# A change to a kernel

A Trainium2 kernel in raw Bass. Each change is traced through the code before it is run; then its result is given, and at the end why.

## The inputs

From the reference program:

~~~python
kernel_name = 'mk_xattn_ffn_d2_seqx_r4_f1dec4'
~~~

The reference program's inputs, by name, type and shape:

~~~text
x: float32 [4, 512, 512]
ctx_1024: float32 [4, 512, 256]
L0_xattn_Wq: float32 [128, 256]
L0_xattn_bq: float32 [128]
L0_xattn_Wk: float32 [128, 256]
L0_xattn_bk: float32 [128]
L0_ffn_gate_cp: float32 [8134]
L0_ffn_up_cp: float32 [8134]
L0_ffn_down_cp: float32 [8134]
L1_xattn_in_proj_w: float32 [512, 256]
L1_xattn_conv_w: float32 [512, 1, 4]
L1_xattn_conv_b: float32 [512]
L1_xattn_x_proj_w: float32 [48, 512]
L1_xattn_dt_proj_w: float32 [512, 16]
L1_xattn_dt_proj_b: float32 [512]
L1_xattn_A_log: float32 [512, 16]
L1_xattn_D: float32 [512]
L1_ffn_gate_kernel: float32 [512, 32]
L1_ffn_gate_proj: float32 [32, 512, 192]
L1_ffn_up_proj: float32 [32, 512, 192]
L1_ffn_down_proj: float32 [32, 192, 512]
~~~

## The kernel

This version passes the check below. Parts that the changes do not touch are left out, as marked.

~~~python
from contextlib import ExitStack
import numpy as np
import concourse.bass as bass
from concourse import mybir
ds = bass.ds
F32 = mybir.dt.float32
F32R = mybir.dt.float32r
F16 = mybir.dt.float16
U8, I32, U32 = mybir.dt.uint8, mybir.dt.int32, mybir.dt.uint32
ALU = mybir.AluOpType
ACT = mybir.ActivationFunctionType
AX = mybir.AxisListType.X
P = 128
NB, L, D = 4, 512, 512
DC = 256
KC = D // P
LT = L // P
NT = NB * LT
DK = 128
DI, NS, R, TAPS = 512, 16, 16, 4
INTER = 2048
NE, M, TOPK = 32, 192, 8
EPS = 1e-5
# ... lines 24 to 28 left out
NSEL = 3 * 2 * KC * 4
ROW = D + NE + 1
GUW, MR = 2 * M, M - P
UNROLL = 8
HALF = UNROLL // 2
AHEAD = UNROLL - 2
NTILE = -(-(NB * L * TOPK // P + NE - 1) // UNROLL) * UNROLL
NMETA = NTILE + UNROLL
NSTEP = NMETA + 2
PADS = 4
# ... lines 39 to 50 left out
def spline_constants():
# ... lines 52 to 70 left out
    powers = np.zeros((3, KC, 2, 4, KC, 2, P), np.float32)
    y = np.arange(P) * r
    for c in range(KC):
        for ab in range(2):
            for p in range(4):
# ... lines 76 to 78 left out
                powers[0, c, ab, p, c, ab] = high
                powers[1, c, ab, p, c, ab] = full - high
                powers[2, c, ab, p, c, ab] = high
    second = (i.reshape(-1, P) != ia[:, None]).T.astype(np.uint8)
    by_gate = second.reshape(P, NG, GW, KC).transpose(1, 0, 3, 2).reshape(NG, P, KC * GW)
# ... lines 84 to 89 stand in the diff
        return nc.dram_tensor(name, shape, F32).ap()
    dt_d, dtu_d, y0_d, y1_d = (dram(n, (NB, P, KC, L)) for n in ("dt_d", "dtu_d", "y0_d", "y1_d"))
    bc_d = dram("bc_d", (NB, 2 * NS, L))
    rows_d = dram("rows_d", (NB * L + PADS * P, ROW))
    coef_d = dram("coef_d", (NSEL, 3, INTER))
    with ctx:
        X = ctx.enter_context(nc.sbuf_tensor("X", [P, NT, D], F32))
# ... lines 97 to 117 stand in the diff
    def sem(name):
        return s.enter_context(nc.semaphore(f"{block_name}_{name}"))
    return sb, sem
def block_a(nc, a, X, ident, negA, kept, bank, powers, first_coef, words, coef_d, dt_d, dtu_d, y0_d, bc_d, passed):
    with ExitStack() as s:
        sb, sem = mem(nc, s, "A")
        ctxT = sb("ctxT", [P, 2, L])
        wqT, wkT = sb("wqT", [P, 2, DK]), sb("wkT", [P, 2, DK])
        bq, bk = sb("bq", [P, 1]), sb("bk", [P, 1])
        inwT = sb("inwT", [P, 2, DI])
        convw, convb = sb("convw", [P, KC, TAPS]), sb("convb", [P, KC])
        xpT = sb("xpT", [P, KC, XP])
        dpT, dpb, Dp = sb("dpT", [XD, DI], F32R), sb("dpb", [P, KC]), sb("Dp", [P, KC])
        alog = sb("alog", [P, KC, NS])
        st, mv, rstd, shift = sb("st", [P, 2 * LT, 6]), sb("mv", [P, 2 * LT, 2]), sb("rstd", [P, 4]), sb("shift", [P, 4])
        warm = sb("warm", [P, 1])
        xn, XT = sb("xn", [P, LT, D]), sb("XT", [P, KC, L])
        att, attT = sb("att", [P, LT, L]), sb("attT", [P, KC, L])
        nmax, rsum, rinv = sb("nmax", [P, 4]), sb("rsum", [P, 4]), sb("rinv", [P, 4])
        qT, kT = sb("qT", [P, L]), sb("kT", [P, L])
        conv, u = sb("conv", [P, KC, L]), sb("u", [P, KC, L])
        xdbl, xbc = sb("xdbl", [XD, L], F32R), sb("xbc", [XP, L])
        pos, ex, one, ln = (sb(n, [P, KC, L]) for n in ("pos", "ex", "one", "ln"))
        dtv, dtu, du = (sb(n, [P, KC, L]) for n in ("dtv", "dtu", "du"))
        taps, table, select = sb("taps", [P, 3, INTER]), sb("table", [P, INTER]), sb("select", [P, NSEL])
        coef = sb("coef", [NSEL, 3, L], F32R)
        raw_dp, raw_pw = pos[0:XD, 0, :], dtu[0:NSEL, :, :].rearrange("p k l -> p (k l)")[:, 0:KC * 2 * P].rearrange("p (k h n) -> p k h n", k=KC, h=2)
        LOW = slice(2 * NSEL // 3, NSEL)
        ld_r, r_done, c_ps, c_hi, c_lo, coef_out = (sem(n) for n in ("ld_r", "r_done", "c_ps", "c_hi", "c_lo", "coef_out"))
        ld_in, ld_first, ld_x, ld_qk, ld_w, ld_ctx = (sem(n) for n in ("ld_in", "ld_first", "ld_x", "ld_qk", "ld_w", "ld_ctx"))
        qk_ps, qk_sb = sem("qk_ps"), sem("qk_sb")
        in_ps, conv_seed, conv_step, conv_done, u_done = (sem(n) for n in ("in_ps", "conv_seed", "conv_step", "conv_done", "u_done"))
        ln_step, ln_root, xn_done, xT_ps, xT_sb = (sem(n) for n in ("ln_step", "ln_root", "xn_done", "xT_ps", "xT_sb"))
        e_ps, row_max, att_exp, att_inv, att_done = (sem(n) for n in ("e_ps", "row_max", "att_exp", "att_inv", "att_done"))
        aT_ps, aT_act, aT_dve, o_ps, x1_done = (sem(n) for n in ("aT_ps", "aT_act", "aT_dve", "o_ps", "x1_done"))
        xd_ps, xd_hi, xd_lo, xd_sb, dt_ps, dt_abs, dt_pos = (sem(n) for n in ("xd_ps", "xd_hi", "xd_lo", "xd_sb", "dt_ps", "dt_abs", "dt_pos"))
        sp_exp, sp_one, sp_ln, sp_fix, dt_done = (sem(n) for n in ("sp_exp", "sp_one", "sp_ln", "sp_fix", "dt_done"))
        dtu_done, du_done, stored, negA_exp = (sem(n) for n in ("dtu_done", "du_done", "stored", "negA_exp"))
# ... lines 156 to 158 left out
        def _(sp):
            def load_ctx(b):
                sp.dma_start(ctxT[:, :, :], a["ctxT"][b]).then_inc(ld_ctx, 16)
            def load_x(b, loaded):
                sp.dma_start(X[:, b * LT:(b + 1) * LT, :], a["x"][b].rearrange("(t p) n -> p t n", p=P)).then_inc(loaded, 16)
# ... lines 164 to 174 left out
            for b in range(NB):
# ... lines 176 to 179 left out
                for wait, dst, src in ((xd_sb, bc_d[b], xbc[XD:XP, :]),
# ... lines 181 to 185 left out
                sp.dma_start(coef_d[:, :, b * L:(b + 1) * L], coef[:, :, :].bitcast(F32)).then_inc(coef_out, 16)
                sp.wait_ge(dtu_done, b + 1)
                sp.dma_start(dtu_d[b], dtu[:, :, :]).then_inc(stored, 16)
                if b == 1:
                    sp.wait_ge(coef_out, 16 * 2)
                    sp.dma_start(first_coef[:, :].bitcast(F32).rearrange("r (t w) -> r t w", t=2), coef_d[:, 0:2, 0:GW]).then_inc(ld_w, 16)
                    sp.dma_start(words[:, :], a["masks"][0]).then_inc(ld_w, 16)
# ... lines 193 to 258 left out
        def _(act):
            def prepare(function):
                act.activation(warm[:, :], convb[:, 0:1], function, scale=0.0)
            def root(b):
                act.wait_ge(ln_step, b * 5 + 3)
                act.activation(rstd[:, :], rstd[:, :], ACT.Sqrt).then_inc(ln_root, 1)
            def root_kept():
                act.wait_ge(ln_step, NB * 5 + 3)
                act.activation(kept[:, 0, 0:2 * LT], kept[:, 0, 0:2 * LT], ACT.Sqrt).then_inc(ln_root, 1)
            def normal(b):
# ... lines 269 to 271 left out
                for t in range(LT):
                    act.activation(xn[:, t, :], X[:, b * LT + t, :], ACT.Identity, bias=shift[:, t:t + 1], scale=rstd[:, t:t + 1]).then_inc(xn_done, 1)
            def silu(b, e):
                act.wait_ge(conv_done, b * 4 + e + 1)
                act.activation(u[:, e, :], conv[:, e, :], ACT.Silu, bias=convb[:, e:e + 1]).then_inc(u_done, 1)
            def turned(b, k):
                act.wait_ge(xT_ps, b * 4 + k + 1)
                act.activation(XT[:, k, :], bank[(6 + k) % 8][:, :], ACT.Copy).then_inc(xT_sb, 1)
            act.wait_ge(ld_in, 16 * 3)
            prepare(ACT.Sqrt)
            for b in range(NB):
                for e in range(KC):
# ... lines 284 to 287 left out
                    act.activation(conv[:, e, :], bank[2 + e][:, :], ACT.Copy, scale=convw[:, e, TAPS - 1:TAPS]).then_inc(conv_seed, 1)
# ... lines 289 to 292 left out
                act.activation(qT[:, :], bank[0][:, :], ACT.Identity, bias=bq[:, 0:1]).then_inc(qk_sb, 1)
# ... lines 294 to 298 left out
                act.activation(kT[:, :], bank[1][:, :], ACT.Identity, bias=bk[:, 0:1]).then_inc(qk_sb, 1)
# ... lines 300 to 340 left out
                for n in range(3):
                    act.wait_ge(c_ps, b * 3 + n + 1)
                    act.activation(coef[:, n, :], bank[2 + n][0:NSEL, :], ACT.Copy).then_inc(c_hi, 1)
# ... lines 344 to 350 left out
        def _(v):
            def ln_sums(b):
# ... lines 353 to 356 left out
                v.sem_inc(passed)
# ... lines 358 to 361 left out
                v.tensor_scalar(rstd[:, :], mv[:, 0:LT, 1], EPS, None, ALU.add).then_inc(ln_step, 1)
            def ln_scale(b):
                v.wait_ge(ln_root, b + 1)
                v.reciprocal(rstd[:, :], rstd[:, :]).then_inc(ln_step, 1)
                v.wait_ge(ln_step, b * 5 + 4)
                v.scalar_tensor_tensor(out=shift[:, :], in0=mv[:, 0:LT, 0], scalar=-1.0, in1=rstd[:, :], op0=ALU.mult, op1=ALU.mult).then_inc(ln_step, 1)
# ... lines 368 to 371 left out
            def kept_variance():
                v.wait_ge(ln_step, NB * 5 + 1)
                v.sem_inc(passed)
# ... lines 375 to 378 left out
                v.tensor_scalar(kept[:, 0, 0:2 * LT], mv[:, :, 1], EPS, None, ALU.add).then_inc(ln_step, 1)
            def kept_scale():
                v.wait_ge(ln_root, NB + 1)
                v.reciprocal(kept[:, 0, 0:2 * LT], kept[:, 0, 0:2 * LT]).then_inc(ln_step, 1)
# ... lines 383 to 385 left out
            for b in range(NB):
# ... lines 387 to 421 left out
                for m in range(4):
                    v.tensor_scalar(att[:, m, :], att[:, m, :], rinv[:, m:m + 1], None, ALU.mult).then_inc(att_done, 1)
# ... lines 424 to 429 left out
                for k in range(2, 4):
                    v.wait_ge(aT_ps, b * 4 + k + 1)
                    v.tensor_copy(attT[:, k, :], bank[2 + k][:, :]).then_inc(aT_dve, 1)
# ... lines 433 to 448 left out
                for n in range(3):
                    v.wait_ge(c_hi, b * 3 + n + 1)
                    v.tensor_tensor(coef[LOW, n, :], bank[2 + n][LOW, :], coef[LOW, n, :], ALU.subtract).then_inc(c_lo, 1)
                for t in range(LT):
# ... lines 453 to 456 left out
                    v.tensor_tensor(X[:, b * LT + t, :], bank[O_BANK[t]][:, :], X[:, b * LT + t, :], ALU.add).then_inc(x1_done, 1)
            kept_scale()
        @block.gpsimd
        def _(g):
# ... lines 461 to 466 left out
            g.dma_start(raw_pw[:, :, :, :], a["powers"]).then_inc(ld_r, 16)
# ... lines 468 to 483 left out
def ln_statistics(v, X, st, mv, rstd, stats, root, n):
    for t in range(NT):
        i = v.bn_stats(st[:, t, :], X[:, t, :])
    i.then_inc(stats, 1)
    v.wait_ge(stats, 4 * n + 1)
    for t in range(NT):
        i = v.bn_aggr(mv[:, t, :], st[:, t, :])
    i.then_inc(stats, 1)
    v.wait_ge(stats, 4 * n + 2)
    v.tensor_scalar(rstd[:, :], mv[:, :, 1], EPS, None, ALU.add).then_inc(stats, 1)
    v.wait_ge(root, n + 1)
    v.reciprocal(rstd[:, :], rstd[:, :]).then_inc(stats, 1)
    v.wait_ge(stats, 4 * n + 4)
def ln_root(act, rstd, stats, root, n):
    act.wait_ge(stats, 4 * n + 3)
    act.activation(rstd[:, :], rstd[:, :], ACT.Sqrt).then_inc(root, 1)
# ... lines 500 to 506 stand in the diff
        Yb, dA = [bank[4], bank[5]], [bank[6], bank[7]]
        Wg, Wu = ([[sb(f"W{n}_{h}{i}", [P, KC, GW], F32R) for h in ("hi", "lo")] for i in range(2)] for n in ("g", "u"))
        Wd = [sb(f"Wd{i}", [P, 2, D]) for i in range(2)]
        msk = words[:, :].bitcast(U8)
        NI, NBC, NR, NDU = 3, 3, 4, KC + 1
# ... lines 512 to 514 left out
        xn = [Wd[1][:, i, :] for i in range(2)]
        spare = dtu[:, NDU - 1, :]
        st, mv = (spare[:, n:n + w].rearrange("p (t s) -> p t s", t=NT) for n, w in ((0, 6 * NT), (6 * NT, 2 * NT)))
        rstd, shift = (spare[:, n * NT:(n + 1) * NT] for n in (8, 9))
        first_down = Wg[1][0][0:NSEL, 0:2, :].rearrange("p c i -> p (c i)")
        REST = range(2 * LT, NT)
        E = sb("E", [P, NR, KC, L])
        ld_bc = [sem(f"ld_bc{i}") for i in range(NBC)]
        ld_dtv = [sem(f"ld_dtv{c}") for c in range(KC)]
        ld_dtu, ld_msk, ld_coef = (sem(n) for n in ("ld_dtu", "ld_msk", "ld_coef"))
        a_ps, b_ps, sil_done, blended, first_done, used, y_ps, add_done = (
            sem(n) for n in ("a_ps", "b_ps", "sil_done", "blended", "first_done", "used", "y_ps", "add_done"))
        dA_done, dbu_done, s_done, prod_done = (sem(n) for n in ("dA_done", "dbu_done", "s_done", "prod_done"))
        last_done = sem("last_done")
        acc_done = [sem(f"acc_done{i}") for i in range(2)]
        stats, root, xn_done, tr, hT_first, hT_done = (sem(n) for n in ("stats", "root", "xn_done", "tr", "hT_first", "hT_done"))
        block = s.enter_context(nc.Block())
        NU = 6
        NJ = 8
# ... lines 534 to 537 left out
        for b in range(NB):
            for j in range(NJ):
                jobs.append(("gate_up", NJ * b + j, 0, 0))
                for pos in range(2):
                    if (j, pos) in unit_at and (b < NB - 1 or j < 4):
                        buf, unit = unit_at[(j, pos)]
                        jobs.append(("unit", NJ * b + j, pos, 2 * b + (1 if buf else 2)))
                jobs.append(("gate_up", NJ * b + j, 1, 0))
        unit_job = {(jj, pos): (n, g) for n, (kind, jj, pos, g) in enumerate(jobs) if kind == "unit" and n >= NU}
        chunk_job = {(jj, pos): n for n, (kind, jj, pos, g) in enumerate(jobs) if kind == "gate_up"}
# ... lines 548 to 550 left out
        def pair(n):
            return (n % 3 if n < NU else n % 2)
        def first_bank(n):
# ... lines 554 to 559 stand in the diff
        def units_ahead(n):
            return sum(kind == "unit" for kind, jj, pos, g in jobs[:n])
        def blends_ahead(n):
            return sum(kind == "unit" and (unit_of(jj, pos) if m >= NU else pos) < 4 for m, (kind, jj, pos, g) in enumerate(jobs[:n]))
        def unit_of(jj, pos):
            return unit_at[(jj % NJ, pos)][1]
# ... lines 566 to 582 left out
        def _(sp):
            def load_dtv(c):
                sp.dma_start(dtv[:, c, :], dt_d[0, :, c, :]).then_inc(ld_dtv[c], 16)
            def load_dtu(b, c):
                sp.dma_start(dtu[:, held_at(b, c), :], dtu_d[b, :, c, :]).then_inc(ld_dtu, 16)
            def load_gate_up(g):
                sp.dma_start(coef[:, :].bitcast(F32).rearrange("r (t w) -> r t w", t=2), coef_d[:, 0:2, g * GW:(g + 1) * GW]).then_inc(ld_coef, 16)
            def load_masks(g):
                sp.dma_start(words[:, :], a["masks"][g]).then_inc(ld_msk, 16)
# ... lines 592 to 607 left out
            sp.dma_start(first_down.bitcast(F32), coef_d[:, 2, 0:D]).then_inc(ld_coef, 16)
# ... lines 609 to 615 left out
            for op in range(NBC, 2 * STEPS):
# ... lines 617 to 623 left out
                if drives and n == 8 and b < NB - 1:
                    if b == 0:
                        sp.wait_ge(xn_done, NT)
                    load_dtu(b + 1, 0)
                group = s // 8 + 1
                if not drives and n % 8 == 0 and group < 2 * NB:
                    units = NU if s == 0 else unit_job[(s // 2 - 1, 1)][0] + 1
# ... lines 631 to 636 stand in the diff
                if n >= 3:
                    pe.wait_ge(used, n - 2 if n < NU + 2 else n - 1)
            def weights(n, unit, g):
# ... lines 640 to 642 left out
                for ab, ps, done in ((0, first_bank(n), a_ps), (1, second_bank(n), b_ps)):
                    if unit < 4:
                        for c in range(2):
                            mm = pe.matmul(ps[:, c * GW:(c + 1) * GW], powers[:, 2 * (unit % 2) + c, ab, :],
                                           coef[:, unit // 2 * GW:(unit // 2 + 1) * GW], start=True, stop=True)
                    else:
                        mm = pe.matmul(ps[:, :], powers[:, 2 * (g % 2) + unit - 4, ab, :], (coef[:, :] if g else first_down), start=True, stop=True)
                    mm.then_inc(done, 1)
            def gate_up(jj, ch):
                n, w, tb = chunk_job[(jj, ch)], jj // 4 % 2, jj % 4
                pair_free(n)
                for ps, W, done in ((first_bank(n), Wg[w], a_ps), (second_bank(n), Wu[w], b_ps)):
                    for k in range(KC):
                        hi, lo = (t[:, k, ch * P:(ch + 1) * P] for t in W)
# ... lines 657 to 661 left out
            def down(jj):
                w = jj // 4 % 2
                pe.wait_ge(used, chunk_job[(jj, 1)] + 1)
                for t in range(LT):
                    if 4 * jj + t >= 2:
                        pe.wait_ge(add_done, 4 * jj + t - 1)
# ... lines 668 to 684 left out
            for jj in range(NB * NJ):
# ... lines 686 to 704 left out
                if jj == 1 or jj == 2:
                    pe.wait_ge(add_done, 4 * jj)
# ... lines 707 to 712 left out
        def _(act):
            def load_dtv(b, c):
                act.wait_ge(dA_done, KC * (NS * b - 1) + c + 1)
                act.dma_start(dtv[:, c, :], dt_d[b, :, c, :]).then_inc(ld_dtv[c], 16)
            def load_down(g):
                act.dma_start(coef[:, :].bitcast(F32), coef_d[:, 2, g // 2 * D:(g // 2 + 1) * D]).then_inc(ld_coef, 16)
# ... lines 719 to 728 left out
            def silu(jj, ch):
                n = chunk_job[(jj, ch)]
                act.wait_ge(a_ps, n + 1)
                if 2 * jj + ch >= NI:
                    act.wait_ge(y_ps, 4 * (jj - 1 + ch))
                act.activation(chunk(jj, ch)[:, :], first_bank(n)[:, :], ACT.Silu).then_inc(sil_done, 1)
            def decay(s, c):
# ... lines 736 to 742 left out
                act.activation(dA[m % 2][:, :], dtv[:, c, :], ACT.Exp, scale=negA[:, c, n:n + 1]).then_inc(dA_done, 1)
# ... lines 744 to 754 left out
            def ln_root(tiles, n):
                act.wait_ge(stats, 5 * n + 3)
                q = slice(tiles[0], tiles[-1] + 1)
                act.activation(rstd[:, q], rstd[:, q], ACT.Sqrt).then_inc(root, 1)
            def turn_hi(t):
                act.wait_ge(tr, t + 1)
                act.activation(hT_hi[:, :, t * P:(t + 1) * P], Yb[t % 2][:, :].rearrange("p (k l) -> p k l", k=KC), ACT.Copy).then_inc(hT_first, 1)
            def normal(t):
                at, by = (shift, rstd) if t in REST else (kept[:, 1, :], kept[:, 0, :])
                act.activation(xn[t % 2], X[:, t, :], ACT.Identity, bias=at[:, t:t + 1], scale=by[:, t:t + 1]).then_inc(xn_done, 1)
# ... lines 765 to 797 left out
            act.wait_ge(stats, 5)
            normal(8)
            normal(9)
            for jj in range(1, NB * NJ):
# ... lines 802 to 811 left out
                if jj < NB * NJ - 1:
# ... lines 813 to 818 left out
                silu(jj, 1)
                if jj == NB * NJ - 1:
                    act.wait_ge(stats, 8)
                    act.activation(kept[:, 0, :], kept[:, 0, :], ACT.Sqrt).then_inc(root, 1)
                if jj == 1 or jj == 2:
                    for t in (4 * jj + 6, 4 * jj + 7):
# ... lines 825 to 830 stand in the diff
                m = msk[:, unit % 2 * 2 * GW:(unit % 2 + 1) * 2 * GW] if unit < 4 else msk[:, 4 * GW + (unit - 4) * D:4 * GW + (unit - 3) * D]
                if g:
                    v.wait_ge(ld_msk, 16 * g)
                v.wait_ge(b_ps, n + 1)
                if unit < 4:
                    v.wait_ge(a_ps, n + 1)
                    v.sem_inc(passed)
                    v.copy_predicated(first_bank(n)[:, :], m, second_bank(n)[:, :]).then_inc(blended, 1)
                else:
                    v.wait_ge(first_done, units_ahead(n) + 1)
                    v.sem_inc(passed)
# ... lines 842 to 846 left out
            def mult(jj, ch):
                n = chunk_job[(jj, ch)]
                v.wait_ge(sil_done, 2 * jj + ch + 1)
                v.wait_ge(b_ps, n + 1)
                v.tensor_tensor(chunk(jj, ch)[:, :], second_bank(n)[:, :], chunk(jj, ch)[:, :], ALU.mult).then_inc(used, 1)
            def add(jj, t):
                v.wait_ge(y_ps, 4 * jj + t + 1)
                x = X[:, jj % 4 * LT + t, :]
                v.tensor_tensor(x, Yb[t % 2][:, :], x, ALU.add).then_inc(add_done, 1)
# ... lines 856 to 882 left out
            def ln_sums(tiles, n):
                ln_first(tiles[LT:]).then_inc(stats, 1)
                v.wait_ge(stats, 5 * n + 1)
                for t in tiles:
                    i = v.bn_aggr(mv[:, t, :], st[:, t, :])
                i.then_inc(stats, 1)
                v.wait_ge(stats, 5 * n + 2)
                q = slice(tiles[0], tiles[-1] + 1)
                v.tensor_scalar(rstd[:, q], mv[:, q, 1], EPS, None, ALU.add).then_inc(stats, 1)
            def ln_scale(tiles, n):
                v.wait_ge(root, n + 1)
                q = slice(tiles[0], tiles[-1] + 1)
                v.reciprocal(rstd[:, q], rstd[:, q]).then_inc(stats, 1)
                v.wait_ge(stats, 5 * n + 4)
                v.scalar_tensor_tensor(out=shift[:, q], in0=mv[:, q, 0], scalar=-1.0, in1=rstd[:, q], op0=ALU.mult, op1=ALU.mult).then_inc(stats, 1)
            def turn_lo(t):
                v.wait_ge(hT_first, t + 1)
                v.tensor_tensor(hT_lo[:, :, t * P:(t + 1) * P], Yb[t % 2][:, :].rearrange("p (k l) -> p k l", k=KC),
                                hT_hi[:, :, t * P:(t + 1) * P], ALU.subtract).then_inc(hT_done, 1)
# ... lines 902 to 932 left out
            for jj in range(1, NB * NJ):
# ... lines 934 to 957 left out
                    turn_lo(4 * jj + 5)
                weigh_last(2 * jj + 1)
# ... lines 960 to 980 stand in the diff
                return t.rearrange("p (o l) -> p o l", o=1).broadcast_to([P, k, L])
            def drive(s):
# ... lines 983 to 987 left out
                for c, end, at in drive_pieces(s):
                    g.tensor_tensor(E[:, s % NR, c:end, :], dtu[:, at:at + end - c, :], spread(BC[op % NBC][:, :], end - c), ALU.mult).then_inc(dbu_done, 1)
# ... lines 990 to 994 left out
            def gather(s):
# ... lines 996 to 1000 left out
                if n == 1:
                    g.dma_start(y1_d[b], E[:, s % NR, :, :]).then_inc(acc_done[s % 2], 16)
                else:
                    g.dma_start((y0_d, y1_d)[n % 2][b], E[:, s % NR, :, :], accum_op=ALU.add).then_inc(acc_done[s % 2], 16)
            def join(b):
                for i in range(2):
                    g.wait_ge(acc_done[i], 16 * NS // 2 * (b + 1))
                g.dma_start(y0_d[b], y1_d[b], accum_op=ALU.add, max_dma_last_dim=4 * KC * L).then_inc(joined, 16)
            drive(0)
            drive(1)
            for s in range(STEPS):
# ... lines 1012 to 1014 left out
                gather(s)
                if s >= NS and s % NS == 3:
# ... lines 1017 to 1043 stand in the diff
        lg, ex, pr, rest = (sb(n, [P, LT, NE]) for n in ("logit", "expo", "prob", "rest"))
        mx, sm, inv, tsum, tinv = (sb(n, [P, LT]) for n in ("mx", "sm", "inv", "tsum", "tinv"))
        top, top_place = sb("top", [P, LT, TOPK]), sb("top_place", [P, NT, TOPK])
        chosen, place = sb("chosen", [P, NT, NE], F16), sb("place", [P, NT, NE])
        need_i, need_s = sb("need_i", [P, NE], I32), sb("need_s", [P, NE], I32)
        need, ends, base = sb("need", [P, NE]), sb("ends", [P, NE]), sb("base", [P, NE])
        slot_i, slot_s, slot_t = (sb(n, [P, NT * TOPK], I32) for n in ("slot_i", "slot_s", "slot_t"))
        sf, tf = sb("sf", [P, NT * TOPK]), sb("tf", [P, NT * TOPK])
        hot_s = [sb(f"hot_s{i}", [P, TOPK, P], F16) for i in range(2)]
        HOT_V = 2
        padded = sb("padded", [P, NMETA])
        ends_c, need_c = sb("ends_c", [NE, 1]), sb("need_c", [NE, 1])
# ... lines 1056 to 1063 stand in the diff
            sem(n) for n in ("r_step", "r_in", "r_exp", "chosen_done", "share_done", "rank_ps"))
        row_out = [sem(f"row_out{i}") for i in range(2)]
        ends_done, endsT_ps, past_done, meta_ps, meta_sb, m_step, hot_done, hot_used, stored = (
            sem(n) for n in ("ends_done", "endsT_ps", "past_done", "meta_ps", "meta_sb", "m_step", "hot_done", "hot_used", "stored"))
        block = s.enter_context(nc.Block())
        out = a["out"]
        blank = pad[:, :].rearrange("p (o n) -> p o n", o=1).broadcast_to([P, PADS, D])
        consts = ((gk[:, :, :], "gk"), (before[:, :], "before"), (ones[:, :], "ones"), (ones_f[:, :], "ones_f"), (pad[:, :], "pad"), (tok[:, :, :], "tok"),
                  (padm[:, :], "padm"), (tok_id[:, :], "tok_id"), (iota_s[:, :], "iota_s"), (iota_t[:, :], "iota_t"), (tau, "tau"), (tau0, "tau0"))
# ... lines 1073 to 1079 stand in the diff
            def store_share(b):
                sp.wait_ge(share_done, b + 1)
                sp.wait_ge(ids_done, 1)
                sp.dma_start(rows_d[b * L:(b + 1) * L, D:ROW].rearrange("(t p) n -> p t n", p=P), share[:, LT * b:LT * b + LT, :]).then_inc(stored, 16)
# ... lines 1084 to 1099 stand in the diff
            sp.wait_ge(W.ld, LOADED)
            W.load(sp, 1, 1)
            sp.wait_ge(ld_c, 16 * len(consts))
            sp.dma_start(out[NB * L:NB * L + PADS * P, :].rearrange("(t p) n -> p t n", p=P), blank).then_inc(stored, 16)
# ... lines 1104 to 1108 left out
            sp.dma_start(rows_d[NB * L:NB * L + PADS * P, 0:D].rearrange("(t p) n -> p t n", p=P), blank).then_inc(stored, 16)
            sp.wait_ge(ids_done, 1)
            sp.dma_start(rows_d[NB * L:NB * L + PADS * P, D:ROW].rearrange("(t p) n -> p t n", p=P), share[:, NT:NT + PADS, :]).then_inc(stored, 16)
# ... lines 1112 to 1120 left out
            sp.wait_ge(W.ld, LOADED * LOAD_AHEAD)
        @block.gpsimd
        def _(g):
# ... lines 1124 to 1131 stand in the diff
            g.wait_ge(x2_done, LT + 1)
            g.tensor_tensor(W.slot(W.gu_lo, 0), W.slot(W.raw_gu, 0), W.slot(W.gu_hi, 0), ALU.subtract).then_inc(W.gu_split, 1)
            g.wait_ge(W.d_hi_done, 1)
            g.wait_ge(x2_done, 2 * LT + 1)
# ... lines 1136 to 1143 left out
            step(g.tensor_scalar(meta[:, EXPERT, :], ev, float(NE - 1), None, ALU.min))
# ... lines 1145 to 1157 left out
            step(g.tensor_scalar(meta[:, SPLITS, 0:NMETA - 1], f0[:, 1:NMETA], 0.0, None, ALU.add))
            step(g.tensor_scalar(meta[:, SPLITS, NMETA - 1:NMETA], f0[:, NMETA - 1:NMETA], 0.0, None, ALU.add))
            step(g.tensor_scalar(f0, ev, float(NE - 1), None, ALU.min))
            step(g.tensor_scalar(f1, dd, float(CODE_GU), None, ALU.mult))
            step(g.tensor_tensor(f0[:, 1:NMETA], f1[:, 0:NMETA - 1], f0[:, 1:NMETA], ALU.add))
            step(g.tensor_scalar(f1, f1, float(SECOND), None, ALU.mult))
            step(g.tensor_tensor(f0[:, 3:NMETA], f1[:, 0:NMETA - 3], f0[:, 3:NMETA], ALU.add))
# ... lines 1165 to 1167 left out
            step(g.tensor_tensor(rounds, rounds, first.broadcast_to([1, NTILE // UNROLL, UNROLL]), ALU.add))
            step(g.tensor_scalar(meta[:, CODE, :], f0, 0.0, None, ALU.add))
# ... lines 1170 to 1185 stand in the diff
                i.then_inc(ln_step, 1)
                v.wait_ge(ln_step, nl[0])
# ... lines 1188 to 1191 left out
            def closer():
                step(v.scalar_tensor_tensor(out=part[:, :], in0=guess[:, :], scalar=1.0, in1=guess[:, :], op0=ALU.mult, op1=ALU.mult))
                step(v.scalar_tensor_tensor(out=part[:, :], in0=part[:, :], scalar=-0.5, in1=rstd[:, :], op0=ALU.mult, op1=ALU.mult))
# ... lines 1195 to 1197 left out
            def add(b):
                for t in range(LT):
                    v.wait_ge(yT_ps, 4 * b + t + 1)
                    v.tensor_tensor(X[:, LT * b + t, :], bank[t][:, :], X[:, LT * b + t, :], ALU.add).then_inc(x2_done, 1)
            def variance(b):
                for t in range(LT):
                    v.wait_ge(x2_done, 4 * b + t + 1)
# ... lines 1205 to 1210 left out
                v.tensor_scalar(rstd2[:, q], mv2[:, q, 1], EPS, None, ALU.add).then_inc(ln_var, 1)
# ... lines 1212 to 1237 left out
                step(v.reciprocal(tinv[:, :], tsum[:, :]))
                v.tensor_tensor(share[:, q, 0:NE], rest[:, :, :], one(tinv), ALU.mult).then_inc(share_done, 1)
# ... lines 1240 to 1256 stand in the diff
            normal(0)
            variance(1)
            add(2)
            gate(3)
# ... lines 1261 to 1271 left out
            v.wait_ge(ld_c, 16 * len(consts))
# ... lines 1273 to 1313 left out
            v.wait_ge(hot_used, NT)
# ... lines 1315 to 1321 left out
        def _(act):
            def split(e):
                act.wait_ge(W.ld, LOADED * (e + 1))
                act.activation(W.slot(W.gu_hi, e), W.slot(W.raw_gu, e), ACT.Copy).then_inc(W.gu_hi_done, 1)
                W.split_down_hi(act, e, e).then_inc(W.d_hi_done, 1)
            def silu(b):
                for t in range(LT):
                    q = LT * b + t
                    at, by = (kept[:, 1, q:q + 1], kept[:, 0, q:q + 1]) if b < NB - 1 else (shift[:, t:t + 1], guess[:, t:t + 1])
                    act.activation(z[b][:, t, :], X[:, q, :], ACT.Silu, bias=at, scale=by).then_inc(z_done, 1)
# ... lines 1332 to 1335 left out
            def rows(b):
# ... lines 1337 to 1340 left out
                for t in range(LT):
                    q = LT * b + t
                    act.activation(row[b % 2][:, t, :], X[:, q, :], ACT.Identity, bias=shift2[:, q:q + 1], scale=rstd2[:, q:q + 1]).then_inc(row_done, 1)
# ... lines 1344 to 1352 left out
                    act.wait_ge(lg_ps, b)
                act.activation(lgT[:, :], bank[7 if b == 0 else b - 1][0:NE, :], ACT.Copy).then_inc(lgT_done, 1)
# ... lines 1355 to 1366 stand in the diff
            hidden(0)
            rows(1)
# ... lines 1369 to 1371 left out
            rows(2)
# ... lines 1373 to 1376 left out
            rows(3)
# ... lines 1378 to 1385 left out
            act.activation(ev, bank[2][0:1, 0:NMETA], ACT.Copy).then_inc(meta_sb, 1)
            act.activation(sc, bank[3][0:1, 0:NMETA], ACT.Copy).then_inc(meta_sb, 1)
# ... lines 1388 to 1396 left out
        def _(pe):
            def turn_y(b):
                if b:
                    pe.wait_ge(g_done, b)
                else:
                    pe.wait_ge(g0_done, 1)
                for t in range(LT):
                    if b:
                        pe.wait_ge(x2_done, LT * (b - 1) + t + 1)
                    for k in range(KC):
                        mm = pe.transpose(bank[t][:, k * P:(k + 1) * P], z[b][:, k, t * P:(t + 1) * P], ident[:, :])
                    mm.then_inc(yT_ps, 1)
# ... lines 1409 to 1418 left out
            def logits(b):
                pe.wait_ge(h_sb, LT * b + LT)
                if b:
                    pe.wait_ge(x2_done, NT)
# ... lines 1423 to 1450 left out
            pe.wait_ge(ld_c, 16 * len(consts))
# ... lines 1452 to 1468 left out
            pe.transpose(bank[1][0:NE, 0:P], need[:, :], ident[:, :]).then_inc(endsT_ps, 1)
            pe.wait_ge(past_done, 1)
            pe.matmul(bank[2][0:1, 0:NMETA], ones_f[0:NE, 0:1], past, start=True, stop=True)
            pe.matmul(bank[3][0:1, 0:NMETA], need_c[:, :], past, start=True, stop=True).then_inc(meta_ps, 1)
            pe.wait_ge(h_sb, NT)
# ... lines 1474 to 1480 left out
class Weights:
    def __init__(self, nc, ctx, a):
        sb, sem = mem(nc, ctx, "W")
        self.a = a
        self.raw_gu, self.raw_d = sb("raw_gu", [P, NRAW, KC * GUW]), sb("raw_d", [P, NRAW, 2 * D])
        self.gu_hi, self.gu_lo = (sb(f"gu_{h}", [P, NSLOT, KC * GUW], F32R) for h in ("hi", "lo"))
        self.d_hi, self.d_lo = (sb(f"d_{h}", [P, NSLOT, 2 * D], F32R) for h in ("hi", "lo"))
        self.ld, self.gu_hi_done, self.d_hi_done, self.gu_split, self.d_split, self.cleared = (sem(n) for n in ("ld", "gu_hi_done", "d_hi_done", "gu_split", "d_split", "cleared"))
    def clear(self, v, first):
        return v.memset(self.d_hi[0:P - MR, first:first + 2, D:2 * D].bitcast(F32), 0.0)
    def split_down_hi(self, act, raw, i):
        act.activation(self.d_hi[:, ds(i, 1), 0:D].rearrange("p o n -> p (o n)"), self.raw_d[:, ds(raw, 1), 0:D].rearrange("p o n -> p (o n)"), ACT.Copy)
        return act.activation(self.d_hi[P - MR:P, ds(i, 1), D:2 * D].rearrange("p o n -> p (o n)"),
                              self.raw_d[P - MR:P, ds(raw, 1), D:2 * D].rearrange("p o n -> p (o n)"), ACT.Copy)
# ... lines 1495 to 1497 left out
    def piece(self, sp, e, i, n):
        raw, name, half = (self.raw_gu, "wgu", KC * GUW // 2) if n < 2 else (self.raw_d, "wd", D)
        cols = slice(n % 2 * half, n % 2 * half + half)
        sp.dma_start(self.slot(raw, i)[:, cols], self.a[name][ds(e, 1), :, cols].rearrange("o p n -> p (o n)")).then_inc(self.ld, 16)
# ... lines 1502 to 1515 stand in the diff
        tokens, spans = sb("tokens", [P, NMETA]), sb("spans", [1, 6, NMETA])
        tokens_done, spans_ps, d_step, drains_done = (sem(n) for n in ("tokens_done", "spans_ps", "d_step", "drains_done"))
        pT, piT, pgu, py = bank[0], [bank[1], bank[7]], [bank[2], bank[3]], [bank[4], bank[5]]
        ld_rows = [sem(f"ld_rows{i}") for i in range(UNROLL)]
        added = [sem(f"added{i}") for i in range(4)]
        indexed = sem("indexed")
        xT_ps, xT_first, xT_sb, gu_ps, sil_done, inner_done, iT_ps, iT_first, iT_sb, y_ps, y_sb = (
            sem(n) for n in ("xT_ps", "xT_first", "xT_sb", "gu_ps", "sil_done", "inner_done", "iT_ps", "iT_first", "iT_sb", "y_ps", "y_sb"))
        block = s.enter_context(nc.Block())
        slot = W.slot
        def field(eng, f, tile, hi):
            return eng.value_load(meta[0:1, f, ds(tile, 1)], min_val=0, max_val=hi)
# ... lines 1528 to 1536 left out
        def _(sp):
# ... lines 1538 to 1540 left out
            with sp.Fori(0, NTILE // UNROLL) as q:
                with sp.If(field(sp, GO, q * UNROLL, 1) > 0):
                    fetch(sp, loads, LOADS, q * UNROLL)
                    to_load = [held(sp, r, 1) for r in loads]
                    for i in range(UNROLL):
                        t = q * UNROLL + i
                        with sp.If(to_load[i] > 0):
                            e = field(sp, EXPERT, t, NE - 1 - LOAD_AHEAD)
                            sp.wait_ge(W.gu_split, e + (LOAD_AHEAD - NRAW + 1))
                            sp.sem_inc(passed)
                            sp.wait_ge(W.d_split, e + (LOAD_AHEAD - NRAW + 1))
                            sp.sem_inc(passed)
                            raw = ring(sp, e, LOAD_AHEAD, NRAW)
                            for n in range(4):
                                sp.wait_ge(W.ld, (e + LOAD_AHEAD) * LOADED + 16 * n)
                                sp.sem_inc(passed)
                                W.piece(sp, e + LOAD_AHEAD, raw, n)
            more, fewer = (sp.value_load(meta[0:1, RLOADS, n:n + 1], min_val=16, max_val=16 * (NTILE // UNROLL + 1)) for n in (NMETA - 1, 0))
            for i in range(UNROLL):
                sp.wait_ge(ld_rows[i], more if i < AHEAD else fewer)
                sp.sem_inc(passed)
            sp.wait_ge(W.ld, LOADED * NE)
        @block.tensor
        def _(pe):
# ... lines 1565 to 1587 left out
            pe.matmul(bank[6][0:1, 0:NMETA], ident[:, P - 1:P], tokens[:, :], start=True, stop=True).then_inc(spans_ps, 1)
# ... lines 1589 to 1640 left out
        def _(act):
# ... lines 1642 to 1644 left out
            def silu(n, i):
                act.wait_ge(gu_ps, n + 1)
                act.activation(sil[i % 2][:, :], pgu[i % 2][:, 0:M], ACT.Silu).then_inc(sil_done, 1)
            def split_gate_up(e1):
                act.wait_ge(W.ld, (e1 + SPLIT_AHEAD) * LOADED)
                act.sem_inc(passed)
# ... lines 1651 to 1799 left out
def kernel(**inputs):
# ... lines 1801 to 1803 left out
    table, taps, select, powers, masks = spline_constants()
# ... lines 1805 to 1851 left out
~~~

## The check

Each version is built for the chip and then run in the instruction-level simulator with its race detector on. The run must end, and the outputs must be finite and agree with the reference within bounds. A version can fail by a data race, a semaphore race, a deadlock, NaN or inf, wrong values, a read of memory that it has not written, or a refusal by the build. The simulator fills memory that was never written with NaN and refuses most reads of bytes that still belong to an earlier tile. The race detector takes semaphore waits and drains, with what follows from them, as order. Queue order serves between TensorE's matmuls and transposes, except in the row-tile case below; on another engine it does not order a compute instruction's write after an earlier compute instruction's read, whatever the distance. It also counts as data races, when nothing orders them, two engines on one PSUM bank and 32-partition quadrant, reads included; two matmuls from different row tiles of one tiling mode into one bank and quadrant; and two Pool instructions in which different Q7 cores both read or both write the same 16 partitions, the cores being counted from each operand's start partition. A wait on an engine's compute instruction covers its earlier compute instructions. Most reads of SBUF or PSUM bytes last written under another tensor's name are refused, padding included.

## Change 1, to the kernel above

~~~diff
--- before.py
+++ after.py
@@ -84,6 +84,9 @@
     by_down = second.reshape(P, D, NG, 2).transpose(2, 0, 3, 1).reshape(NG, P, 2 * D)
     masks = np.concatenate([by_gate, by_down], 2)
     return (table.reshape(P, INTER).astype(np.float32), taps, select.reshape(P, NSEL), powers.reshape(NSEL, KC, 2, P), masks)
+SEAM_LEAD = 536
+def quarters(t):
+    return [t[:, k, :].rearrange("p (t l) -> p t l", t=LT) for k in range(KC)]
 def build(nc, a):
     ctx = ExitStack()
     def dram(name, shape):
@@ -97,21 +100,29 @@
         ident = ctx.enter_context(nc.sbuf_tensor("ident", [P, P], F32))
         negA = ctx.enter_context(nc.sbuf_tensor("negA", [P, KC, NS], F32))
         kept = ctx.enter_context(nc.sbuf_tensor("kept", [P, 2, NKEPT], F32))
+        last_st = ctx.enter_context(nc.sbuf_tensor("last_st", [P, LT, 6], F32))
         bank = [ctx.enter_context(nc.psum_tensor(f"bank{i}", [P, 512], F32)) for i in range(8)]
         passed = ctx.enter_context(nc.semaphore("passed"))
         joined = ctx.enter_context(nc.semaphore("joined"))
+        z_done, g0_done = (ctx.enter_context(nc.semaphore(n)) for n in ("z_done", "g0_done"))
+        ld_y = [ctx.enter_context(nc.semaphore(f"ld_y{i}")) for i in range(2)]
         with ExitStack() as s:
             powers = s.enter_context(nc.sbuf_tensor("powers", [NSEL, KC, 2, P], F32R))
             coef = s.enter_context(nc.sbuf_tensor("coef", [NSEL, D], F32R))
             words = s.enter_context(nc.sbuf_tensor("masks", [P, GW + D // 2], I32))
             block_a(nc, a, X, ident, negA, kept, bank, powers, coef, words, coef_d, dt_d, dtu_d, y0_d, bc_d, passed)
-            hT_hi, hT_lo = (s.enter_context(nc.sbuf_tensor(f"hT_{h}", [P, KC, NB * L], F32R)) for h in ("hi", "lo"))
-            block_b(nc, a, X, ident, negA, kept, bank, hT_hi, hT_lo, coef, words, powers, coef_d, dt_d, dtu_d, bc_d, y0_d, y1_d, passed, joined)
+            with nc.sbuf_tensor("hT_hi", [P, KC, NB * L], F32R) as hT_hi:
+                pass
+            shared = s.enter_context(nc.sbuf_tensor("seam_b", [P, KC, NB * L], F32))
+            hT_lo = s.enter_context(nc.sbuf_tensor("hT_lo", [P, KC, NB * L], F32R))
+            block_b(nc, a, X, ident, negA, kept, last_st, bank, quarters(shared), hT_hi, hT_lo, coef, words, powers, coef_d, dt_d, dtu_d, bc_d, y0_d, y1_d, passed, joined, z_done, g0_done, ld_y)
         meta = ctx.enter_context(nc.sbuf_tensor("meta", [1, FIELDS, NMETA], I32))
         idx_all = ctx.enter_context(nc.sbuf_tensor("idx_all", [P, NMETA], I32))
+        lead = ctx.enter_context(nc.sbuf_tensor("lead", [P, SEAM_LEAD], F32))
+        seam = ctx.enter_context(nc.sbuf_tensor("seam_c", [P, KC, NB * L], F32))
         W = Weights(nc, ctx, a)
-        block_c(nc, a, X, ident, kept, bank, meta, idx_all, W, y0_d, y1_d, rows_d, joined)
-        block_d(nc, a, X, ident, bank, meta, idx_all, W, rows_d, passed)
+        block_c(nc, a, X, ident, kept, last_st, bank, quarters(seam), lead, meta, idx_all, W, y0_d, rows_d, joined, z_done, g0_done, ld_y)
+        block_d(nc, a, X, ident, bank, seam, meta, idx_all, W, rows_d, passed)
 def mem(nc, s, block_name):
     def sb(name, shape, dt=F32):
         return s.enter_context(nc.sbuf_tensor(f"{block_name}_{name}", shape, dt))
@@ -500,7 +511,7 @@
 def ln_tile(v, X, t, mv, rstd, out):
     mean, scale = (c.rearrange("p o -> p o") for c in (mv[:, ds(t, 1), 0], rstd[:, ds(t, 1)]))
     return v.tensor_scalar(out, X[:, ds(t, 1), :].rearrange("p o n -> p (o n)"), mean, scale, ALU.subtract, ALU.mult)
-def block_b(nc, a, X, ident, negA, kept, bank, hT_hi, hT_lo, coef, words, powers, coef_d, dt_d, dtu_d, bc_d, y0_d, y1_d, passed, joined):
+def block_b(nc, a, X, ident, negA, kept, last_st, bank, shared, hT_hi, hT_lo, coef, words, powers, coef_d, dt_d, dtu_d, bc_d, y0_d, y1_d, passed, joined, z_done, g0_done, ld_y):
     with ExitStack() as s:
         sb, sem = mem(nc, s, "B")
         A_, B_ = [bank[0], bank[2]], [bank[1], bank[3]]
@@ -554,6 +565,8 @@
             return (A_ + dA[:1])[pair(n)]
         def second_bank(n):
             return (B_ + dA[1:])[pair(n)]
+        LAST = chunk_job[(NB * NJ - 1, 1)]
+        z, y_in = shared[0:2], shared[2:4]
         EARLY = range(3 * LT)
         late = dtu[:, 1, :]
         late_st, late_mv = (late[:, n:n + w].rearrange("p (t s) -> p t s", t=3 * LT) for n, w in ((0, 18 * LT), (18 * LT, 6 * LT)))
@@ -631,6 +644,12 @@
                     sp.wait_ge(used, units)
                     load_gate_up(group)
                     load_masks(group)
+            sp.wait_ge(joined, 16 * 2)
+            sp.wait_ge(b_ps, LAST + 1)
+            for b in range(2):
+                sp.dma_start(y_in[b], y0_d[b]).then_inc(ld_y[b], 16)
+            for b in range(2):
+                sp.wait_ge(ld_y[b], 16)
         @block.tensor
         def _(pe):
             def pair_free(n):
@@ -825,6 +844,10 @@
                         turn_hi(t)
                         if t + 2 < NT:
                             normal(t + 2)
+            act.wait_ge(b_ps, LAST + 1)
+            act.wait_ge(stats, 10)
+            for q in range(2 * LT):
+                act.activation(z[q // LT][:, q % LT, :], X[:, q, :], ACT.Silu, bias=kept[:, 1, q:q + 1], scale=kept[:, 0, q:q + 1]).then_inc(z_done, 1)
         @block.vector
         def _(v):
             def blend(n, unit, g):
@@ -960,21 +983,28 @@
                 if jj > NB * NJ - 3:
                     late_sums(EARLY[(jj + 2 - NB * NJ) * LT:(jj + 3 - NB * NJ) * LT])
             late_sums(EARLY[2 * LT:]).then_inc(stats, 1)
+            mult(NB * NJ - 1, 1)
             v.wait_ge(stats, 6)
             for t in EARLY:
                 i = v.bn_aggr(late_mv[:, t, :], late_st[:, t, :])
             i.then_inc(stats, 1)
             v.wait_ge(stats, 7)
             v.tensor_scalar(kept[:, 0, :], late_mv[:, :, 1], EPS, None, ALU.add).then_inc(stats, 1)
-            mult(NB * NJ - 1, 1)
-            for t in range(2):
-                add(NB * NJ - 1, t)
+            def last_sums(t):
+                v.wait_ge(add_done, 4 * (NB * NJ - 1) + t + 1)
+                return v.bn_stats(last_st[:, t, :], X[:, NT - LT + t, :])
+            add(NB * NJ - 1, 0)
             v.wait_ge(root, 2)
             v.reciprocal(kept[:, 0, :], kept[:, 0, :]).then_inc(stats, 1)
             v.wait_ge(stats, 9)
             v.scalar_tensor_tensor(out=kept[:, 1, :], in0=late_mv[:, :, 0], scalar=-1.0, in1=kept[:, 0, :], op0=ALU.mult, op1=ALU.mult).then_inc(stats, 1)
-            for t in range(2, LT):
+            for t in range(1, LT):
                 add(NB * NJ - 1, t)
+                last_sums(t - 1)
+            last_sums(LT - 1)
+            v.wait_ge(z_done, LT)
+            v.wait_ge(ld_y[0], 16)
+            v.tensor_tensor(z[0], y_in[0], z[0], ALU.mult).then_inc(g0_done, 1)
         @block.gpsimd
         def _(g):
             def spread(t, k):
@@ -1017,27 +1047,28 @@
                     join(s // NS - 1)
             for i in range(2):
                 g.wait_ge(acc_done[i], 16 * (STEPS // 2))
+            g.dma_start(y0_d[NB - 1], y1_d[NB - 1], accum_op=ALU.add, max_dma_last_dim=4 * KC * L).then_inc(joined, 16)
             g.wait_ge(joined, 16 * (NB - 1))
-def block_c(nc, a, X, ident, kept, bank, meta, idx_all, W, y0_d, y1_d, rows_d, joined):
+def block_c(nc, a, X, ident, kept, last_st, bank, shared, lead, meta, idx_all, W, y0_d, rows_d, joined, z_done, g0_done, ld_y):
     with ExitStack() as s:
         sb, sem = mem(nc, s, "C")
-        st, mv, rstd, shift = sb("st", [P, LT, 6]), sb("mv", [P, LT, 2]), sb("rstd", [P, LT]), sb("shift", [P, LT])
+        mv, rstd, shift = sb("mv", [P, LT, 2]), sb("rstd", [P, LT]), sb("shift", [P, LT])
         st2, mv2, rstd2, shift2 = sb("st2", [P, NT, 6]), sb("mv2", [P, NT, 2]), sb("rstd2", [P, NT]), sb("shift2", [P, NT])
         spare = [t[:, 2:4, :].rearrange("p s n -> p (s n)").bitcast(F32) for t in (W.gu_hi, W.gu_lo)]
         small = [t[:, 2:4, :].rearrange("p s n -> p (s n)").bitcast(F32) for t in (W.d_hi, W.d_lo)]
-        z = [sb(f"z{i}", [P, LT, L])[:, :, :] for i in range(2)] + [small[n].rearrange("p (t l) -> p t l", t=LT) for n in (1, 0)]
-        y = [t[:, 0:LT * L].rearrange("p (t l) -> p t l", t=LT) for t in spare]
+        z, row = shared[0:2], shared[2:4]
+        z = z + [small[n].rearrange("p (t l) -> p t l", t=LT) for n in (1, 0)]
+        y = row + [t[:, 0:LT * L].rearrange("p (t l) -> p t l", t=LT) for t in spare]
         HOT_END = LT * L + TOPK * NSTEP // 2
         hot_t = [t[:, LT * L:HOT_END].bitcast(F16).rearrange("p (k n) -> p k n", k=TOPK) for t in spare]
         tau, past = (spare[0][0:NE, HOT_END + n * NMETA:HOT_END + (n + 1) * NMETA] for n in range(2))
         tau0 = spare[1][0:1, HOT_END:HOT_END + NMETA]
         ev, sc, dd, f0, f1, i0, i1 = (small[0][0:1, n * NMETA:(n + 1) * NMETA] for n in range(7))
         i0, i1 = i0.bitcast(I32), i1.bitcast(I32)
-        row = [sb(f"row{i}", [P, LT, D]) for i in range(2)]
         share = sb("share", [P, NT + PADS, NE + 1])
         gk, hT = sb("gk", [P, KC, NE]), sb("hT", [P, LT, D])
         before, ones, ones_f = sb("before", [P, P], F16), sb("ones", [P, P], F16), sb("ones_f", [P, NE])
-        pad, tok, padm, tok_id = sb("pad", [P, D]), sb("tok", [P, 2, NT]), sb("padm", [P, NMETA]), sb("tok_id", [P, NT + PADS], I32)
+        pad, tok, padm, tok_id = lead[:, 0:D], sb("tok", [P, 2, NT]), sb("padm", [P, NMETA]), sb("tok_id", [P, NT + PADS], I32)
         neg_tf, twice = sb("neg_tf", [P, NT * TOPK]), sb("twice", [P, NMETA])
         guess, part = sb("guess", [P, LT]), sb("part", [P, LT])
         iota_s, iota_t = sb("iota_s", [P, P], F16), sb("iota_t", [P, NSTEP], F16)
@@ -1056,8 +1087,8 @@
         lgT = sb("lgT", [NE, L])
         ids_done, lgT_done = sem("ids_done"), sem("lgT_done")
         slots_done, hot_a_done = sem("slots_done"), sem("hot_a_done")
-        ld_y, ld_c = [sem(f"ld_y{i}") for i in range(2)], sem("ld_c")
-        stats, z_done, g0_done, g_done, yT_ps, x2_done = (sem(n) for n in ("stats", "z_done", "g0_done", "g_done", "yT_ps", "x2_done"))
+        ld_c = sem("ld_c")
+        stats, g_done, yT_ps, x2_done = (sem(n) for n in ("stats", "g_done", "yT_ps", "x2_done"))
         ln_step, ln_var, ln_rooted, ln_done, row_done, h_ps, h_sb, lgT_ps, lg_ps = (
             sem(n) for n in ("ln_step", "ln_var", "ln_rooted", "ln_done", "row_done", "h_ps", "h_sb", "lgT_ps", "lg_ps"))
         r_step, r_in, r_exp, chosen_done, share_done, rank_ps = (
@@ -1073,7 +1104,7 @@
         @block.sync
         def _(sp):
             def load_y(b):
-                sp.dma_start(y[b % 2], y0_d[b]).then_inc(ld_y[b % 2], 16)
+                sp.dma_start(y[b], y0_d[b]).then_inc(ld_y[b % 2], 16)
             def store_rows(b):
                 sp.wait_ge(row_done, 4 * b + 4)
                 sp.dma_start(rows_d[b * L:(b + 1) * L, 0:D].rearrange("(t p) n -> p t n", p=P), row[b % 2][:, :, :]).then_inc(row_out[b % 2], 16)
@@ -1084,16 +1115,12 @@
             def store_x(b):
                 sp.wait_ge(x2_done, 4 * b + 4)
                 sp.dma_start(out[b * L:(b + 1) * L, :].rearrange("(t p) n -> p t n", p=P), X[:, b * LT:(b + 1) * LT, :]).then_inc(stored, 16)
-            load_y(0)
-            load_y(1)
+            load_y(2)
             W.load(sp, 0, 0)
+            sp.wait_ge(joined, 16 * NB)
+            load_y(3)
             for dst, name in consts:
                 sp.dma_start(dst, a[name]).then_inc(ld_c, 16)
-            sp.wait_ge(g0_done, 1)
-            load_y(2)
-            sp.wait_ge(g_done, 1)
-            sp.wait_ge(joined, 16 * NB)
-            load_y(3)
             store_x(0)
             store_x(1)
             store_rows(0)
@@ -1124,8 +1151,6 @@
             W.clear(g, 0).then_inc(W.cleared, 1)
             g.memset(share[:, NT:NT + PADS, :], 0.0).then_inc(m_step, 1)
             g.wait_ge(m_step, 1)
-            g.wait_ge(ld_y[0], 16)
-            g.dma_start(y0_d[NB - 1], y1_d[NB - 1], accum_op=ALU.add, max_dma_last_dim=4 * KC * L).then_inc(joined, 16)
             g.wait_ge(ld_c, 16 * len(consts))
             g.tensor_copy(share[:, :, NE:NE + 1].bitcast(I32), tok_id[:, :].rearrange("p (t o) -> p t o", o=1)).then_inc(ids_done, 1)
             g.wait_ge(W.gu_hi_done, 1)
@@ -1170,16 +1195,6 @@
             g.wait_ge(joined, 16 * NB)
         @block.vector
         def _(v):
-            for t in range(LT):
-                i = v.bn_stats(st[:, t, :], X[:, NT - LT + t, :])
-            i.then_inc(stats, 1)
-            v.wait_ge(stats, 1)
-            for t in range(LT):
-                i = v.bn_aggr(mv[:, t, :], st[:, t, :])
-            i.then_inc(stats, 1)
-            v.wait_ge(stats, 2)
-            v.tensor_scalar(rstd[:, :], mv[:, :, 1], EPS, None, ALU.add).then_inc(stats, 1)
-            v.wait_ge(stats, 3)
             nr, nl = [0], [0]
             def ln_next(i):
                 nl[0] += 1
@@ -1240,17 +1255,22 @@
             def gate(b):
                 v.wait_ge(z_done, 4 * b + 4)
                 v.wait_ge(ld_y[b % 2], 16 * (b // 2) + 16)
-                v.tensor_tensor(z[b], y[b % 2], z[b], ALU.mult).then_inc(g_done if b else g0_done, 1)
+                v.tensor_tensor(z[b], y[b], z[b], ALU.mult).then_inc(g_done, 1)
+            gate(1)
+            add(0)
+            for t in range(LT):
+                i = v.bn_aggr(mv[:, t, :], last_st[:, t, :])
+            i.then_inc(stats, 1)
+            v.wait_ge(stats, 1)
+            v.tensor_scalar(rstd[:, :], mv[:, :, 1], EPS, None, ALU.add).then_inc(stats, 1)
+            v.wait_ge(stats, 2)
             seed = guess[:, :].bitcast(I32)
             step(v.tensor_scalar(seed, rstd[:, :].bitcast(I32), 1, None, ALU.logical_shift_right))
             step(v.tensor_scalar(seed, seed, -1.0, RSQRT_SEED, ALU.mult, ALU.add))
             closer()
             closer()
-            gate(0)
             closer()
             v.scalar_tensor_tensor(out=shift[:, :], in0=mv[:, :, 0], scalar=-1.0, in1=guess[:, :], op0=ALU.mult, op1=ALU.mult).then_inc(stats, 1)
-            gate(1)
-            add(0)
             variance(0)
             add(1)
             gate(2)
@@ -1355,12 +1375,10 @@
             def expo(b):
                 act.wait_ge(r_in, b + 1)
                 act.activation(ex[:, :, :], lg[:, :, :], ACT.Exp).then_inc(r_exp, 1)
-            silu(0)
-            silu(1)
             silu(2)
-            act.wait_ge(stats, 4)
+            split(0)
+            act.wait_ge(stats, 3)
             silu(3)
-            split(0)
             sqrt(0)
             rows(0)
             sqrt(1)
@@ -1502,14 +1520,15 @@
     def load(self, sp, e, i):
         for n in range(4):
             self.piece(sp, e, i, n)
-def block_d(nc, a, X, ident, bank, meta, idx_all, W, rows_d, passed):
+def block_d(nc, a, X, ident, bank, floor, meta, idx_all, W, rows_d, passed):
     with ExitStack() as s:
         sb, sem = mem(nc, s, "D")
-        rows_all = sb("rows", [P, UNROLL * ROW])
+        flat = floor[:, :, :].rearrange("p k l -> p (k l)")
+        rows_all = flat[:, 0:UNROLL * ROW]
         rows = [rows_all[:, i * ROW:(i + 1) * ROW] for i in range(UNROLL)]
         source = [sb(f"source{i}", [P, HALF], I32) for i in range(2)]
         xT_hi, xT_lo = ([sb(f"xT_{h}{i}", [P, KC * P], F32R) for i in range(2)] for h in ("hi", "lo"))
-        sil, inner = [sb(f"sil{i}", [P, M]) for i in range(2)], [sb(f"inner{i}", [P, 2 * P]) for i in range(2)]
+        sil, inner = ([flat[:, at + i * n:at + (i + 1) * n] for i in range(2)] for at, n in ((UNROLL * ROW, M), (UNROLL * ROW + 2 * M, 2 * P)))
         iT_hi, iT_lo = ([sb(f"iT_{h}{i}", [P, 2 * P], F32R) for i in range(2)] for h in ("hi", "lo"))
         ysb = sb("y", [P, UNROLL, D])
         first_counts = sb("first_counts", [1, 4])
~~~

### Trace

1. The diff in order.
- New `SEAM_LEAD = 536` and `quarters(t)`, which gives four [P, LT, L] views.
- `build`: adds `last_st`; makes `z_done`, `g0_done`, `ld_y` outer semaphores; frees `hT_hi` at once and puts `seam_b` after it; adds `lead` and `seam_c` after `meta` and `idx_all`.
- `block_b`: `z` and `y_in` are quarters of `seam_b`. SP waits on `joined` and loads y0_d[0..1]; ACT runs eight Silu; DVE moves the last `mult`, takes statistics and gates batch 0; Pool issues the fourth join.
- `block_c`: takes z, y and row from `seam_c`, pad from `lead`; drops two loads, the fourth join, bn_stats, `gate(0)`, `silu(0)`, `silu(1)`; reorders the rest.
- `block_d`: rows, sil and inner become slices of `seam_c`.

2. Do the two seams share an address? Before `seam_b` stand powers (4·2·128·4 = 4096 B), coef (2048 B) and masks. One mask row is KC·GW + 2·D bytes; with GW = INTER/8 = 256 that is 2048 B. The sum is 8192 B. Before `seam_c`: NTILE = 160, NMETA = 168, so meta and idx_all take (FIELDS+1)·672 B, and lead takes 2144 B. 8192 − 2144 = 6048 = 9·672, so FIELDS = 8 makes the bases equal. FIELDS is in an omitted line, but the exact division shows the intent: `seam_c` lies on the bytes of `seam_b`.

3. Is `hT_hi` still read when the seam is written? The size is 4·2048·4 = 32 KiB for both. SP and ACT each do `wait_ge(b_ps, LAST + 1)`, and LAST is the last job, because units of the last batch need j < 4. TensorE matmuls complete in program order, so that closes the matmul reads. DVE's `turn_lo` reads are far earlier, and PE consumes their `hT_done` product; its exact wait lies in omitted lines.

4. Batch-0 work in block B. ACT reads kept after `stats` 10: the increments are five from `ln_sums` and `ln_scale`, then late_sums 6, bn_aggr 7, EPS 8, reciprocal 9, shift 10. The moved `mult` carries no stats increment, so ACT's wait for 8 keeps its meaning. X tiles 0 to 7 had their adds long before, ahead on the DVE queue of increment 10. DVE waits `z_done` 4 and `ld_y[0]` 16 before the product. Those operands are SBUF fp32, which is legal, and both were written as `seam_b`.

5. `last_sums(t)` waits `add_done` 124 + t + 1; `add(…,0)` gives 125 and the three others 126 to 128. bn_stats therefore reads finished tiles. `bn_aggr` in block C reads `last_st` under the same name after the block boundary. Its stats targets become 1, 2 and 3, matching ACT's `wait_ge(stats, 3)`.

6. Is SP's `wait_ge(joined, 16 * 2)` a completion of joins 0 and 1? Pool's `join(b)` issues `accum_op=ALU.add` with `then_inc(joined, 16)`. Its printed waits are on `acc_done` only. It is called at s = 19, 35 and 51, for b = 0, 1 and 2. The change issues b = 3 after s = 63. All four use one semaphore, which ends at 64. SP reaches its wait at the tail, after its group loads, and also waits for `b_ps` later; neither holds back join 2.

7. Can the increments mix? The Trainium skill's page on DMA says a DMA's 16 increments arrive from engines that finish independently, that no order holds between DMAs of one queue, and that two DMAs in flight on one semaphore can let an early count pass. With join 0 landed (16), 32 could be made of part of join 1 and part of join 2 if both were in flight together. Then `sp.dma_start(y_in[1], y0_d[1])` would read y0_d[1] while join 1 still adds into it.

8. Could some line order join 2 after join 1's landing? `join(2)` waits `acc_done[i]` for 16·8·3, which counts gathers. Pool's only printed wait on `joined` in block B is after the loop. Lines 1012 to 1014 and 996 to 1000 are left out; a `joined` wait there would have served nothing in the earlier version, whose first `joined` consumer waited for all three joins. No printed wait on `joined` stands between joins 1 and 2.

9. The same question stands in Pool's own tail. Formerly only three joins were issued before `g.wait_ge(joined, 16 * (NB - 1))`, so 48 meant all of them. Now the fourth DMA is issued directly before that wait, so 48 could be met by pieces of join 3 if join 2 were still incomplete. This mixture needs no omitted line if join 2 can still be incomplete there: the two Pool instructions are adjacent. After it, block C's `load_y(2)` reads y0_d[2] with no other `joined` wait; `load_y(3)` does wait for 64.

10. Does the rest of the kernel avoid such mixtures? `W.piece` in block D is preceded by `wait_ge(W.ld, … + 16 * n)`, `W.load(sp, 1, 1)` by `wait_ge(W.ld, LOADED)`, and `acc_done` and `ld_rows` are split per slot. The joins have no such wait on `joined` before them.

11. Block C names. `gate(1)` reads `y[1]` and `z[1]`, `turn_y(0)` reads `z[0]`; all three are views of `seam_c`. Who wrote those bytes? ACT, SP's DMA and DVE, all under `seam_b`; the block C hunk removed `silu(0)`, `silu(1)`, `gate(0)` and both loads. No printed line rewrites them as `seam_c` before the reads. By the check, most reads of bytes last written under another tensor's name are refused, so this is likely a failure, in the next block.

12. Remaining places. `load_y(2)` and `load_y(3)` go to spare in W, away from z. `row` reuses y[0] and y[1]: rows(0) follows `ln_done`-type waits behind variance(0), after `gate(1)` on DVE. `pad` in `lead` is DMA-filled under its own name. In block D, `rows_all`, `sil` and `inner` need 8·545 + 384 + 512 = 5256 of 8192 floats, which fits. The space total there cannot be formed, since NRAW and NSLOT are omitted.

13. Ranking. Two suspects stand: partial waits on `joined` with later joins in flight (block B's end) and cross-name reads of `seam_c` (block C's start). The first would be met earlier, and if nothing orders the last join after join 2, the adjacent issue and wait in Pool's tail create it irrespective of timing. The forecast is a semaphore race on `joined`, with the refused read as the next candidate.

Verdict before the run: it fails with a semaphore race (chance of passing: 8 in 100).

### Result

The version read memory that it had not written, or went out of bounds.

~~~text
RuntimeError: Attempt to read data for sbuf tensor seam_c (id: 81) accessed memory that's potentially conflicting with
  - seam_b (line 116, 
~~~

## Trying a fix

Step 11 found this fault. The reader `seam_c` (id 81) is block C's handle; `seam_b`, line 116, is the name under which block B wrote z and `y_in`. One handle must serve writer and reader. Step 9's and step 6's partial `joined` waits are changed too.

~~~diff
--- before.py
+++ after.py
@@ -122,5 +122,5 @@
         seam = ctx.enter_context(nc.sbuf_tensor("seam_c", [P, KC, NB * L], F32))
         W = Weights(nc, ctx, a)
-        block_c(nc, a, X, ident, kept, last_st, bank, quarters(seam), lead, meta, idx_all, W, y0_d, rows_d, joined, z_done, g0_done, ld_y)
+        block_c(nc, a, X, ident, kept, last_st, bank, quarters(shared), lead, meta, idx_all, W, y0_d, rows_d, joined, z_done, g0_done, ld_y)
         block_d(nc, a, X, ident, bank, seam, meta, idx_all, W, rows_d, passed)
 def mem(nc, s, block_name):
@@ -645,5 +645,5 @@
                     load_gate_up(group)
                     load_masks(group)
-            sp.wait_ge(joined, 16 * 2)
+            sp.wait_ge(joined, 16 * (NB - 1))
             sp.wait_ge(b_ps, LAST + 1)
             for b in range(2):
@@ -1048,6 +1048,6 @@
             for i in range(2):
                 g.wait_ge(acc_done[i], 16 * (STEPS // 2))
+            g.wait_ge(joined, 16 * (NB - 1))
             g.dma_start(y0_d[NB - 1], y1_d[NB - 1], accum_op=ALU.add, max_dma_last_dim=4 * KC * L).then_inc(joined, 16)
-            g.wait_ge(joined, 16 * (NB - 1))
 def block_c(nc, a, X, ident, kept, last_st, bank, shared, lead, meta, idx_all, W, y0_d, rows_d, joined, z_done, g0_done, ld_y):
     with ExitStack() as s:
~~~

Block C now reads z and y through the handle that wrote them, while `seam_c` still reserves the bytes and serves block D. As with `hT_hi`, the handle outlives its allocation; this needs equal bases, which rests on the left-out FIELDS being 8. Both waits for 48 count joins 0 to 2, and join 3 is issued only after that count. No wait cycle appears. A left-out access to the seam, or a race that the refusal hid, remains the main risk. Chance of passing: 80 in 100.

The patched version passed the check.

The run confirms that one handle for z and y satisfies the name rule, not that either `joined` hunk was needed; it was not made on a chip. If the bases are equal, the handle hunk leaves every address as it was and only quiets the refusal. The `joined` hunks take away the partial counts of steps 7 and 9, but `sp.wait_ge(joined, 16 * (NB - 1))` holds the loads of y0_d[0..1] back for join 2 as well. The address match still rests on the left-out FIELDS; one allocation around both blocks would remove that.

## Why change 1 failed

The deciding rule is the check's own: most reads of bytes last written under another tensor's name are refused. Before the change block C loaded y and computed z itself, and read each through the tensor under which it had written it. What crossed the block boundary, such as X and `kept`, did so through one handle each.

The `joined` waits have a separate rule: an increment that a wait does not count is safe when it is ordered after the wait or after the increments that the wait counted. Before the change the fourth join was issued in block C, after Pool's wait for the first three.

On a chip the failing version was likely unharmed by the name: the bytes before the two seams are equal in number if FIELDS is 8, and its definition is not printed.

The trace in hindsight. Step 11 reached the cause, yet step 13 put it second. The refused read is certain on every schedule. For `joined`, an early 48 needs join 2, issued at s = 51, to be incomplete when the last join is issued after s = 63, and before that Pool waits on `acc_done` for every gather. Step 13's "irrespective of timing" passes over that.

The first run got through block B's `joined` waits without a report and ended at the refused read, and the passing run tested them only as mended.

Step 3's reason for LAST is wrong, though its conclusion holds: LAST is the last job because `jobs.append(("gate_up", NJ * b + j, 1, 0))` closes every j after its units, whatever the `j < 4` condition admits.

Step 7 goes too far with "no order holds between DMAs of one queue": within one ring a later packet's write comes after an earlier packet's read. A read or a write after an earlier write is not ordered there, and nothing is ordered across engines, but `join(2)` first waits on `acc_done` for gathers that Pool issued after join 1, and each engine's increment lands only after its earlier writes, so the mixture that it describes is not possible here.

Step 9's "This mixture needs no omitted line" is too strong: the `acc_done` waits printed just before the last join count gathers that Pool issued after `join(2)`, and each engine's increment lands only after its earlier writes, so 48 is joins 0 to 2. Step 8 passes over the same effect of the `acc_done` waits in `join`.

Step 2's sums hold, but the overlap of the two seams, equal bases or not, is why the name mattered.

To carry over. When a change carries data through separately allocated tensors that share bytes, check that each read of those bytes uses the name of their last write. Rank such a certain refusal above a race whose report is less sure.
